# A change to a kernel

A Trainium2 kernel in raw Bass. Each change is traced through the code before it is run; then its result is given, and at the end why.

## The inputs

From the reference program:

~~~python
kernel_name = 'mk_decoder_preln_d2_seqx_r8_0cbc77'
~~~

The reference program's inputs, by name, type and shape:

~~~text
x: float32 [16, 128, 256]
ctx_2048: float32 [16, 128, 256]
L0_attn_w_q: float32 [256, 256]
L0_attn_w_k: float32 [256, 256]
L0_attn_w_v: float32 [256, 256]
L0_attn_w_o: float32 [256, 256]
L0_xattn_w: float32 [256]
L0_xattn_u: float32 [256]
L0_ffn_w1: float32 [704, 256]
L0_ffn_w2: float32 [704, 256]
L0_ffn_w3: float32 [256, 704]
L1_attn_Wq: float32 [256, 256]
L1_attn_Wk: float32 [64, 256]
L1_attn_Wv: float32 [64, 256]
L1_attn_Wo: float32 [256, 256]
L1_xattn_Wq: float32 [512, 256]
L1_xattn_Wk: float32 [256, 64]
L1_xattn_Wv: float32 [256, 64]
L1_xattn_Wsk: float32 [256, 64]
L1_xattn_Wsv: float32 [256, 64]
L1_xattn_Wo: float32 [256, 256]
L1_ffn_W_base: float32 [256, 256]
L1_ffn_b_base: float32 [256]
L1_ffn_A_s: float32 [256, 16]
L1_ffn_B_s: float32 [16, 256]
L1_ffn_A_r: float32 [6, 256, 16]
L1_ffn_B_r: float32 [6, 16, 256]
L1_ffn_W_router: float32 [256, 6]
L1_ffn_b_router: float32 [6]
~~~

## The kernel

This version passes the check below. Parts that the changes do not touch are left out, as marked.

~~~python
from contextlib import ExitStack
import numpy as np
import concourse.bass as bass
from concourse import mybir
F32 = mybir.dt.float32
F16 = mybir.dt.float16
BF16 = mybir.dt.bfloat16
ALU = mybir.AluOpType
ACT = mybir.ActivationFunctionType
AX = mybir.AxisListType
P = 128
NB = 16
C = 256
HID = 704
HPAD = 768
NE, RANK = 6, 16
MAGIC = 12582912.0
LN_EPS = 1e-5
BIG = -1e30
QSCALE8 = float(1.0 / np.sqrt(np.float32(8.0)))
def wait(eng, sem, value):
    if value > 0:
        eng.wait_ge(sem, value)
def wait_apart(eng, sem, value, scratch):
    eng.wait_ge(sem, value)
    eng.memset(scratch, 0.0)
def clear_semaphores(nc, sems):
    ids = sorted(x.num for x in sems)
    firsts = [n for n in ids if n - 1 not in ids]
    lasts = [n for n in ids if n + 1 not in ids]
    for first, last in zip(firsts, lasts):
        nc.gpsimd.sem_clear(range(first, last + 1))
    nc.all_engine_barrier()
class Net:
    pass
class Arena:
    def __init__(self, nc, offset, size):
        self.nc, self.at, self.end = nc, offset, offset + size
    def tile(self, name, shape, dt=F32):
        handle = self.nc.alloc_sbuf_tensor_at(name, shape, dt, offset=self.at)
        self.at += -(-int(np.prod(shape[1:])) * (2 if dt in (F16, BF16) else 4) // 32) * 32
        assert self.at <= self.end, (name, self.at, self.end)
        return handle
def order(text):
    out = []
    for word in text.split():
        shift = 0
        for sign in "+-":
            if sign in word:
                word, steps_away = word.split(sign)
                shift = int(sign + steps_away)
        name, _, arg = word.partition(".")
        out.append((name, int(arg or 0), shift))
    return out
ORDERS = {
# ... lines 56 to 111 left out
        DOWN-1 LORA-2 TR UP-2"""),
}
def setup_stage(nc, net, dram, arena, l0_vs):
    sums, mean, inv = arena.tile("abs_sums", [P, 7], F32), arena.tile("abs_means", [P, 7], F32), arena.tile("inv_means", [P, 7], F32)
    wa = arena.tile("w_attn_f32", [P, 2, 4 * C], F32)
    w12, w3 = arena.tile("w12_f32", [P, 2, 2, HPAD], F32), arena.tile("w3_f32", [P, 6, C], F32)
    masks = arena.tile("masks_f32", [P, 2, P], F32)
    ps = net.banks[0]
    s_wa, s_const, s_wf = net.sem("w_attn_loaded"), net.sem("const_loaded"), net.sem("w_ffn_loaded")
    s_zero, s_dve, s_tot, s_tern = net.sem("memory_begun"), net.sem("setup_dve_chain"), net.sem("totals_ready"), net.sem("w_attn_ternary")
    stage = Net()
    consts = [(net.ones[:], dram["ones"]), (net.ident16[:], dram["ident16"]), (net.ident[:], dram["ident"]), (masks[:], dram["masks"])]
    mats = [(wa[:, :, m * C:(m + 1) * C], net.w_l0[:, :, m * C:(m + 1) * C]) for m in range(4)]
    mats += [(w12[:, :, m, :], net.w12[:, :, m, :]) for m in range(2)] + [(w3[:], net.w3[:])]
    cleared = [l0_vs, net.hw] + net.mm
    ZEROED = 5 + len(cleared) + 2
    def turn(t):
        return clock("l0", NB, t)
    def sp_program(sp):
# ... lines 131 to 133 left out
        for dst, src in consts:
            sp.dma_start(dst, src).then_inc(s_const, 16)
        net.load_x(sp, 1)
        sp.wait_ge(s_zero, 3)
        loads = [(w12[:, :, 0, 0:HID], dram["w1"]), (w12[:, :, 1, 0:HID], dram["w2"]),
                 (w3[:, 0:5, :], dram["w3"][0:640].rearrange("(t p) n -> p t n", p=P)), (w3[0:64, 5, :], dram["w3"][640:704])]
        for k, (dst, src) in enumerate(loads):
            yield turn(LOADS[0] + LOADS[1] * k)
            sp.dma_start(dst, src).then_inc(s_wf, 16)
        for q in range(2, 4):
            yield turn(LOADS[0] + LOADS[1] * (2 + q))
            net.load_x(sp, q)
        for k, (dst, src) in enumerate(net.late_loads):
            yield turn(LOADS[2] + LOADS[3] * k)
            sp.dma_start(dst, src).then_inc(net.s_late, 16)
    def pool_program(pool):
        yield opening("l0")
# ... lines 151 to 162 left out
        for m in range(4, 7):
            for z in range(3):
# ... lines 165 to 167 left out
                cut = (lambda t: t[:, :, 256 * z:256 * z + 256]) if m < 6 else (lambda t: t[:, 2 * z:2 * z + 2, :])
                pool.tensor_scalar(cut(dst), cut(src), MAGIC, None, ALU.subtract).then_inc(net.s_ffn, 1)
    def dve_program(dve):
        yield turn(SETUP[0])
        done = [0]
        def chained(ins):
            done[0] += 1
            ins.then_inc(s_dve, 1)
        def abs_sum(m):
            chained(dve.tensor_reduce(sums[:, m:m + 1], mats[m][0], AX.XY, ALU.add, apply_absolute_value=True))
        def rounded(m):
            src = mats[m][0]
            chained(dve.tensor_scalar(src, src, inv[:, m:m + 1], 1.0, ALU.mult, ALU.min))
            dve.wait_ge(s_dve, done[0])
            chained(dve.tensor_scalar(src, src, -1.0, MAGIC, ALU.max, ALU.add))
# ... lines 183 to 191 left out
        for m in range(4):
            rounded(m)
        dve.tensor_copy(net.gain_l0[:, 1:4], mean[:, 1:4])
        chained(dve.tensor_scalar(net.gain_l0[:, 0:1], mean[:, 0:1], 0.25, None, ALU.mult))
        dve.wait_ge(s_const, 16 * len(consts))
        dve.tensor_copy(net.identb[:], net.ident[:])
        for dst, heads, m in ((net.cmask[:, 0], 4, 0), (net.cmask[:, 1], 4, 1)):
            ins = dve.tensor_copy(dst.rearrange("p (h k) -> p h k", k=P), masks[:, m].unsqueeze(1).to_broadcast([P, heads, P]))
        chained(ins)
        for m in range(4, 7):
            yield turn(SETUP[2] + SETUP[3] * (m - 4))
            if m == 4:
                dve.wait_ge(s_zero, 3)
                dve.wait_ge(s_wf, 4 * 16)
            abs_sum(m)
# ... lines 207 to 220 left out
    def pe_program(pe):
        yield opening("l0")
        pe.wait_ge(s_dve, 4)
        pe.wait_ge(s_const, 16 * len(consts))
        pe.matmul(ps[:, 0:4], net.ones[:], sums[:, 0:4], start=True, stop=True).then_inc(s_tot, 1)
        yield turn(SETUP[4] - 0.02)
        pe.wait_ge(s_dve, 19)
        pe.matmul(ps[:, 4:7], net.ones[:], sums[:, 4:7], start=True, stop=True).then_inc(s_tot, 1)
    def act_program(act):
        for m in range(4):
            yield turn(SETUP[1] + 0.04 * m)
            src, dst = mats[m]
            act.wait_ge(s_dve, 8 + 2 * m)
            act.activation(dst, src, ACT.Copy, bias=-MAGIC).then_inc(s_tern, 1)
    stage.programs = {"sp": sp_program, "pool": pool_program, "dve": dve_program, "act": act_program, "pe": pe_program}
    stage.left = {0: [(s_dve, 21)]}
    stage.s_zero, stage.s_dve, stage.s_const, stage.s_tern, stage.zeroed = s_zero, s_dve, s_const, s_tern, ZEROED
    return stage
SETUP, SPREAD, LOADS = (0.05, 0.12, 3.55, 0.5, 5.1), (6.2, 7.3, 0.66, 2.0), (1.3, 0.7, 4.4, 0.55, 14.2, 0.2)
PACE = {"l0": (0, 8, 8.0, 11.73), "mix": (150.0, 1.35, 15.88, 5.97), "l1a": (263.0, 1.53, 8.18, 15.58), "l1x": (441.5, 6.93, 13.05, 26.37), "moe": (677.0, 5.96, 4.55, 4)}
TIMES = {
# ... lines 242 to 278 left out
def clock(stage, n, turn):
    start, fill, pace, drain = PACE[stage]
    return start + fill * min(turn - 1, 0) + pace * min(max(turn - 1, 0), n - 1) + drain * max(turn - n, 0)
def pieces(stage, engine, n):
    words = ORDERS[stage, engine]
    shifts = [shift for _, _, shift in words]
    for it in range(-max(shifts), n - min(shifts)):
        for (name, arg, shift), part in zip(words, TIMES[stage, engine]):
            b = it + shift
            if 0 <= b < n:
                yield clock(stage, n, it + part), name, arg, b, b % 2
def opening(stage):
    return clock(stage, 2, -max(shift for (name, _), words in ORDERS.items() if name == stage for _, _, shift in words))
def merge(*programs):
    ahead = [(next(program), k, program) for k, program in enumerate(programs)]
    while ahead:
        ahead.sort(key=lambda entry: entry[:2])
        _, k, program = ahead.pop(0)
        time = next(program, None)
        if time is not None:
            ahead.append((time, k, program))
def take(pe, left, *banks):
    for bank in banks:
        for sem, value in left[bank]:
            pe.wait_ge(sem, value)
def prepare_windows(pool, net):
    at = [clock("l0", NB, LOADS[4] + LOADS[5] * k) for k in range(9)]
    yield at[0]
    pool.wait_ge(net.s_late, 16 * len(net.late_loads))
    pool.tensor_copy(net.xq0[:].rearrange("p (x e k) -> p x e k", e=2, k=64),
                     net.xwin[:, 0, 0:2, :].unsqueeze(1).to_broadcast([P, 4, 2, 64])).then_inc(net.s_fit, 1)
    for x in range(2):
        yield at[x + 1]
# ... lines 312 to 318 left out
    halves = [net.ident[:, 64 * j:64 * j + 64].unsqueeze(1).to_broadcast([P, 8, 64]) for j in range(2)]
    pool.tensor_tensor(net.identr[:].rearrange("p (r q) -> p r q", q=64), halves[0], halves[1], ALU.add).then_inc(net.s_fit, 1)
    yield at[7]
    pool.tensor_scalar(net.w_l1x_c[:, :, 0:256], net.w_l1x_c[:, :, 0:256], QSCALE8, None, ALU.mult).then_inc(net.s_fit, 1)
    yield at[8]
    pool.tensor_scalar(net.w_l1x_x[:, :, 64:320], net.w_l1x_x[:, :, 64:320], QSCALE8, None, ALU.mult).then_inc(net.s_fit, 1)
EVEN, ODD = 53 * 1024, 67 * 1024
FITTED = 9
def l0_stage(nc, net, dram, prev, arena, vs):
    def sb(name, shape, dt=F32):
        return arena.tile(f"l0_{name}", shape, dt)
    def sem(name):
        return net.sem(f"l0_{name}")
    X, D, NH, NC_ = net.X, 16, 16, 4
    stage = Net()
    banks = net.banks
    b_tail, b_qk, b_xv, b_s, b_st, b_ot = banks[0], banks[1], banks[2], banks[3:5], banks[5:7], banks[7]
    stats, mv, ve = sb("stats", [P, 6]), sb("mean_var", [P, 2, 2]), sb("var_eps", [P, 2, 1])
    rstd, nb = sb("rstd", [P, 2, 1]), sb("neg_mean_rstd", [P, 2, 1])
    xn, tq, xq = sb("xn", [P, 2, C]), sb("x_magic", [P, C]), sb("xq", [P, C], F16)
    amax, sc = sb("amax", [P, 2, 3]), sb("scales", [P, 2, 3])
    xt = sb("xT", [P, 2, P], F16)
    qs, ks = sb("q_stack", [P, 2, NH // 2, P], F16), sb("k_stack", [P, 2, NH // 2, P], F16)
    mm = net.mm[0]
    qt, kt = sb("qT", [P, 3, NH // 2, P], F16), sb("kT", [P, 3, NH // 2, P], F16)
    mt = sb("neg_maxT", [NH, P], F16)
    prob = sb("probs", [P, 8, 512])
    ots = sb("oT_raw", [P, 512])
    rden, o, to, oq = sb("rden", [P, NH]), sb("o", [P, C]), sb("o_magic", [P, C]), sb("oq", [P, C], F16)
    omax, so = sb("omax", [P, 3]), sb("o_scale", [P, 2])
    ot = sb("oT", [P, 2, P], F16)
    s_f1, s_nb = sem("ln_chain"), sem("rstd_neg_mean_ready")
# ... lines 351 to 355 left out
    s_s, s_max, s_mtp, s_mt = sem("scores_ready"), sem("max_done"), sem("maxT_in_psum"), sem("maxT_ready")
# ... lines 357 to 361 left out
    def twice(src):
        return src.rearrange("p (h d) -> p h d", d=D).unsqueeze(2).to_broadcast([P, NH, 2, D])
    def sp_program(sp):
        yield opening("l0") + 0.02
        for at, piece, c, b, bp in pieces("l0", "sp", NB):
            yield at
            if piece == "G":
                sp.wait_ge(s_hi, 2 * (b + 1))
                sp.wait_ge(s_lo2, 2 * (b + 1))
                wait(sp, s_st, (b - 2) * 2)
                sp.dma_start_transpose(qt[:, b % 3, :, :], qs[:, bp].rearrange("p x t -> p (x t)")).then_inc(s_bt[bp], 16)
                sp.dma_start_transpose(kt[:, b % 3, :, :], ks[:, bp].rearrange("p x t -> p (x t)")).then_inc(s_bt[bp], 16)
    def pool_program(pool):
        yield opening("l0") + 0.005
        pool.wait_ge(prev.s_zero, 5)
        for at, piece, c, b, bp in pieces("l0", "pool", NB):
# ... lines 378 to 388 left out
    def dve_program(dve):
        yield opening("l0")
        def quant_scale(step, src, s3):
            if step == 0:
                return dve.tensor_reduce(s3[:, 0:1], src, AX.X, ALU.max, apply_absolute_value=True)
            if step == 1:
                return dve.tensor_scalar(s3[:, 1:2], s3[:, 0:1], 1e-5, 1.0 / 127.0, ALU.max, ALU.mult)
            return dve.reciprocal(s3[:, 2:3], s3[:, 1:2])
        for at, piece, c, b, bp in pieces("l0", "dve", NB):
# ... lines 398 to 409 left out
            elif piece == "F1c":
                dve.wait_ge(s_f1, b * 3 + 2)
                dve.tensor_scalar(ve[:, bp, :], mv[:, bp, 1:2], LN_EPS, None, ALU.add).then_inc(s_f1, 1)
            elif piece == "F3b":
                dve.wait_ge(s_xn, b + 1)
# ... lines 415 to 420 left out
            elif piece == "F8s":
# ... lines 422 to 424 left out
                wait(dve, s_lo, 2 * (b - 1))
                dve.tensor_scalar(sc[:, bp, :], net.gain_l0[:, 0:3], amax[:, bp, 1:2], None, ALU.mult).then_inc(s_sc, 1)
            elif piece == "F8b":
                dve.wait_ge(s_hi, 2 * (b + 1))
# ... lines 429 to 432 left out
            elif piece == "S":
                if b == 0 and c == 0:
                    dve.wait_ge(prev.s_zero, prev.zeroed)
                if c == 0:
                    wait(dve, s_mtp, b)
                dve.wait_ge(s_s, 2 * b + c // 2 + 1)
                dve.tensor_reduce(mm[:, 4 * c:4 * c + 4], b_s[c % 2][:].rearrange("p (h k) -> p h k", k=P),
                                  AX.X, ALU.max, negate=True).then_inc(s_max, 1)
            elif piece == "T1":
                dve.wait_ge(s_t1, b + 1)
                dve.reciprocal(rden[:], tail[:, :, D]).then_inc(s_t3, 1)
            elif piece == "T1b":
                dve.wait_ge(s_t3, b * 5 + 1)
                wait(dve, s_oq, 2 * b - 1)
                dve.tensor_tensor(o[:].rearrange("p (y d) -> p y d", d=D), tail[:, :, 0:D],
                                  rden[:].unsqueeze(2).to_broadcast([P, NH, D]), ALU.mult).then_inc(s_t2, 1)
            elif piece == "T3":
                dve.wait_ge(s_t2, b + 1)
# ... lines 451 to 455 left out
            elif piece == "T3s":
                dve.wait_ge(s_t3, b * 5 + 4)
                dve.tensor_scalar(so[:, bp:bp + 1], net.gain_l0[:, 3:4], omax[:, 1:2], None, ALU.mult).then_inc(s_t3, 1)
            elif piece == "T5":
                dve.wait_ge(s_t3, b * 5 + 5)
# ... lines 461 to 463 left out
    def act_program(act):
        yield opening("l0")
        for at, piece, c, b, bp in pieces("l0", "act", NB):
# ... lines 467 to 479 left out
            elif piece == "F5":
                act.wait_ge(s_xtp, b + 1)
                wait(act, s_proj, b)
                act.copy(xt[:].rearrange("p a t -> p (a t)"), b_xv[:, 256:384].bitcast(F16)).then_inc(s_xt, 1)
            elif piece == "F8v":
                if b == 0:
# ... lines 486 to 498 left out
                dst = q_slots[bp][:, :, 0:2, :] if c == 0 else k_slots[bp][:, :, 0:4:2, :]
                act.activation(dst, twice(b_qk[:, 256 * c:256 * c + 256]), ACT.Copy,
                               scale=sc[:, bp, c:c + 1]).then_inc(s_hi, 1)
            elif piece == "M":
                act.wait_ge(s_mtp, b + 1)
                wait(act, s_st, 2 * b)
                act.copy(mt[:], b_s[0][0:NH, 0:64].bitcast(F16)).then_inc(s_mt, 1)
            elif piece == "ST":
                act.wait_ge(s_st, 2 * b + c // 2 + 1)
                wait(act, s_pv, b - 1)
                act.activation(prob[:, 4 * bp + c, :], b_st[c % 2][:], ACT.Exp).then_inc(s_exp, 1)
            elif piece == "OE":
                act.wait_ge(s_pv, b + 1)
                wait(act, s_t1, b)
                act.copy(ots[:], b_ot[:]).then_inc(s_oe, 1)
            elif piece == "T3d":
                act.wait_ge(s_t3, b * 5 + 4)
# ... lines 516 to 521 left out
            elif piece == "T4":
                act.wait_ge(s_t4, b + 1)
                wait(act, s_y, b)
                act.copy(ot[:].rearrange("p a t -> p (a t)"), b_tail[:, 0:128].bitcast(F16)).then_inc(s_ot, 1)
    def pe_program(pe):
        yield opening("l0")
        for at, piece, c, b, bp in pieces("l0", "pe", NB):
# ... lines 529 to 547 left out
            elif piece == "S":
                if b == 0 and c == 0:
                    pe.wait_ge(prev.s_dve, 16)
                if c == 0:
                    pe.wait_ge(s_bt[bp], 16 * b - 16 * bp + 32)
                    wait(pe, s_mt, b)
                wait(pe, s_max, b * NC_ + 2 * c)
                for j in range(2):
                    pe.matmul(b_s[j][:], net.identb[:], net.cmask[:, 0, :], start=True, stop=False, skip_group_check=True)
                for x in range(4):
                    for j in range(2):
                        rows = slice(64 * j, 64 * j + 64)
                        ins = pe.matmul(b_s[j][:, P * x:P * x + P], qt[rows, b % 3, 4 * c + x, :], kt[rows, b % 3, 4 * c + x, :],
                                        start=False, stop=x == 3, skip_group_check=True)
                ins.then_inc(s_s, 1)
            elif piece == "M":
                pe.wait_ge(s_max, (b + 1) * NC_)
                pe.transpose(b_s[0][:, 0:64].bitcast(F16), mm[:], net.ident16[:]).then_inc(s_mtp, 1)
            elif piece == "ST":
                wait(pe, s_exp, b * NC_ + 2 * c)
                for j in range(2):
                    pe.matmul(b_st[j][:], net.identb[:], net.cmask[:, 1, :], start=True, stop=False, skip_group_check=True)
                for x in range(4):
                    for j in range(2):
                        rows = slice(64 * j, 64 * j + 64)
                        pe.matmul(b_st[j][:, P * x:P * x + P], kt[rows, b % 3, 4 * c + x, :], qt[rows, b % 3, 4 * c + x, :],
                                  start=False, stop=False, skip_group_check=True)
                if c == 0:
                    pe.wait_ge(s_mt, b + 1)
                for j in range(2):
                    for x in range(4):
                        h = 8 * c + 4 * j + x
                        ins = pe.matmul(b_st[j][:, P * x:P * x + P], net.ident16[0:NH, h:h + 1].to_broadcast([NH, P]), mt[:],
                                        start=False, stop=x == 3, skip_group_check=True)
                ins.then_inc(s_st, 1)
            elif piece == "PV":
                pe.wait_ge(s_v, b + 1)
                pe.wait_ge(s_exp, (b + 1) * NC_)
                wait(pe, s_oe, b)
                for x in range(4):
# ... lines 588 to 617 left out
def l1a_stage(nc, net, dram, prev, before, arena):
    def sb(name, shape, dt=F32):
        return arena.tile(f"l1a_{name}", shape, dt)
    def sem(name):
        return net.sem(f"l1a_{name}")
    X, D, NS, MROW = net.X, 8, 8, 32
    banks = net.banks
    b_tail, b_proj, b_s, b_st, b_ot = banks[0], banks[1], banks[2:5], banks[5:7], banks[7]
# ... lines 626 to 630 left out
    vs, mm = net.v_l1a, net.mm[1]
    qt, kt = sb("qT", [P, 3, 16, P], F16), sb("kT", [P, 3, 4, P], F16)
    mt = sb("neg_maxT", [32, P], F16)
# ... lines 634 to 639 left out
    s_s, s_max, s_mtp, s_mt, s_md = sem("scores_ready"), sem("max_done"), sem("maxT_in_psum"), sem("maxT_ready"), sem("max_rows_written")
# ... lines 641 to 643 left out
    stage = Net()
    def slots(stack, p2):
        return stack[:, p2].rearrange("p x (j e) -> p (x j) e", j=2)[:, :, 0:32].rearrange("p y (t d) -> p y t d", d=D)
    q_slots, k_slots = [slots(qs, p2) for p2 in range(2)], [slots(ks, p2) for p2 in range(2)]
    def sp_program(sp):
        yield opening("l1a")
        for at, piece, c, b, bp in pieces("l1a", "sp", NB):
            yield at
            if piece == "G":
# ... lines 653 to 655 left out
                sp.dma_start_transpose(qt[:, b % 3, :, :], qs[:, bp].rearrange("p x t -> p (x t)")).then_inc(s_bt[bp], 16)
                sp.dma_start_transpose(kt[:, b % 3, :, :], ks[:, bp].rearrange("p x t -> p (x t)")).then_inc(s_bt[bp], 16)
            if piece == "M":
                sp.wait_ge(s_mt, b + 1)
                for j in range(2):
                    row = 64 * j + MROW
                    sp.dma_start(qt[row:row + 1, b % 3, :, :], mt[16 * j:16 * j + 16, :]).then_inc(s_md, 16)
    def pool_program(pool):
        yield opening("l1a")
        pool.wait_ge(before.s_x, NB)
        src_of = [pf[:, p2, 0:320].rearrange("p (h d) -> p h d", d=D) for p2 in range(2)]
        for at, piece, c, b, bp in pieces("l1a", "pool", NB):
# ... lines 668 to 698 left out
        for at, piece, c, b, bp in pieces("l1a", "dve", NB):
# ... lines 700 to 739 left out
        for at, piece, c, b, bp in pieces("l1a", "act", NB):
# ... lines 741 to 777 left out
        for at, piece, c, b, bp in pieces("l1a", "pe", NB):
# ... lines 779 to 857 left out
def l1x_stage(nc, net, dram, prev, before, arena):
    def sb(name, shape, dt=F32):
        return arena.tile(f"l1x_{name}", shape, dt)
    def sem(name):
        return net.sem(f"l1x_{name}")
    X, D, NS, MROW = net.X, 8, 8, 32
    banks = net.banks
    b_tail, b_proj, b_s, b_st, b_ot = banks[0], banks[1], banks[2:5], banks[5:7], banks[7]
# ... lines 866 to 870 left out
    vs, mm = net.v_stack[:].rearrange("p (c g e) -> p c g e", c=3, e=64), net.mm[2]
    qt, kt = sb("qT", [P, 3, 16, P], F16), sb("kT", [P, 3, 4, 4, 64], F16)
    mt = sb("neg_maxT", [32, P], F16)
# ... lines 874 to 879 left out
    s_s, s_max, s_mtp, s_mt, s_md = sem("scores_ready"), sem("max_done"), sem("maxT_in_psum"), sem("maxT_ready"), sem("max_rows_written")
# ... lines 881 to 884 left out
    def slots(stack, p2):
        return stack[:, p2].rearrange("p x (j e) -> p (x j) e", j=2)[:, :, 0:32].rearrange("p y (t d) -> p y t d", d=D)
# ... lines 887 to 890 left out
        def load_ctx(b, bp):
            src = dram["ctx_projected"][b]
            sp.dma_start(cp[:, bp, :], src[:, 0:320]).then_inc(s_ctx[bp], 16)
        sp.wait_ge(before.s_cps, 16 * NB)
        load_ctx(0, 0)
        for at, piece, c, b, bp in pieces("l1x", "sp", NB):
# ... lines 897 to 927 left out
        for at, piece, c, b, bp in pieces("l1x", "pool", NB):
# ... lines 929 to 944 left out
        for at, piece, c, b, bp in pieces("l1x", "dve", NB):
# ... lines 946 to 995 left out
    def act_program(act):
        yield opening("l1x")
        act.wait_ge(before.s_x, NB // 2)
        for p2 in range(2):
            act.wait_ge(prev.s_bt[p2], 16 * NB)
        for at, piece, c, b, bp in pieces("l1x", "act", NB):
            yield at
            if piece == "F5":
                act.wait_ge(s_xtp, b + 1)
                wait(act, s_proj, b)
                act.copy(xt[:].rearrange("p a t -> p (a t)"), b_proj[:, 0:256]).then_inc(s_xt, 1)
            elif piece == "V":
                act.wait_ge(s_lok, b + 1)
# ... lines 1009 to 1013 left out
            elif piece == "F8a":
# ... lines 1015 to 1022 left out
                else:
                    act.wait_ge(s_pf, b + 1)
                    src = pf[:, bp].rearrange("p (y d) -> p y d", d=D).unsqueeze(2).to_broadcast([P, 32, 2, D])
                    act.copy(q_slots[bp][:, :, 0:2, :], src).then_inc(s_hi, 1)
            elif piece == "M":
                act.wait_ge(s_mtp, b + 1)
                wait(act, s_md, 64 * b)
                act.copy(mt[:], b_s[2][0:32, 0:64].bitcast(F16)).then_inc(s_mt, 1)
            elif piece == "ST":
                act.wait_ge(s_st, b * 6 + c // 2 + 1)
                wait(act, s_pv, b * 2 + c // 6 - 1)
                act.activation(prob[:, c, :], b_st[c % 2][:], ACT.Exp).then_inc(s_exp, 1)
            elif piece == "OE":
                act.wait_ge(s_pv, b * 2 + c + 1)
                wait(act, s_t1, (b - 2) * 2 + c + 1)
                act.copy(ots[:, 2 * bp + c, :], b_ot[:]).then_inc(s_oe, 1)
            elif piece == "T4":
                act.wait_ge(s_t4, b + 1)
                wait(act, s_y, b)
                act.copy(ot[:].rearrange("p a t -> p (a t)"), b_tail[:, 0:256]).then_inc(s_ot, 1)
    def pe_program(pe):
        yield opening("l1x")
        pe.wait_ge(net.s_fit, FITTED)
        for at, piece, c, b, bp in pieces("l1x", "pe", NB):
# ... lines 1047 to 1063 left out
            elif piece == "S":
# ... lines 1065 to 1068 left out
                if c == 1:
                    wait(pe, s_mt, b)
                wait(pe, s_max, 12 * b + max(2 * c - 1, 0))
                z = 0 if c < 2 else 1
# ... lines 1073 to 1085 left out
            elif piece == "M":
                pe.wait_ge(s_max, 12 * (b + 1))
                pe.transpose(b_s[2][:, 0:64].bitcast(F16), mm[:], net.ident16[:]).then_inc(s_mtp, 1)
            elif piece == "ST":
                if c == 0:
                    pe.wait_ge(s_md, 64 * (b + 1))
                if b == 0 and c == 0:
                    take(pe, prev.left, 5, 6)
                wait(pe, s_exp, 12 * b + 2 * c)
                tiles = [(b_st[j], slice(64 * j, 64 * j + 64)) for j in range(2)]
                if c % 3 < 2:
                    s = 2 * (c // 3) + c % 3
                    for z in range(2):
                        for ps, rows in tiles:
                            pe.matmul(ps[:].rearrange("p (r z q) -> p r z q", r=4, z=2)[:, :, z, :], net.xkm[rows, z, :],
                                      net.identr[rows, 0:256].rearrange("p (r q) -> p r q", r=4), start=z == 0, stop=False,
                                      skip_group_check=True)
                    for ps, rows in tiles:
                        ins = pe.matmul(ps[:], kt[rows, b % 3, s, 0:2, :].rearrange("p x k -> p (x k)"),
                                        qt[rows, b % 3, 4 * s:4 * s + 4, :].rearrange("p r q -> p (r q)"),
                                        start=False, stop=True, skip_group_check=True)
                else:
                    for ps, rows in tiles:
                        pe.matmul(ps[:], net.xkm[rows, 2, :], net.identr[rows, :], start=True, stop=False,
                                  skip_group_check=True)
                    for x in range(2):
                        s = 2 * (c // 3) + x
                        for ps, rows in tiles:
                            ins = pe.matmul(ps[:, 256 * x:256 * x + 256], kt[rows, b % 3, s, 2:4, :].rearrange("p x k -> p (x k)"),
                                            qt[rows, b % 3, 4 * s:4 * s + 4, 64:P], start=False, stop=True,
                                            skip_group_check=True)
                ins.then_inc(s_st, 1)
            elif piece == "PV":
                if c == 0:
                    pe.wait_ge(s_v, b + 1)
# ... lines 1121 to 1159 left out
def mix_stage(nc, net, dram, prev, arena):
    NP, W, NM = NB // 2, 2 * P, HPAD // P
    def sb(name, shape, dt=F32):
        return arena.tile(f"mix_{name}", shape, dt)
    def sem(name):
        return net.sem(f"mix_{name}")
    X = net.X
# ... lines 1167 to 1205 left out
    def flat(t):
        return t.rearrange("p h t -> p (h t)")
# ... lines 1208 to 1212 left out
        for at, piece, c, i, ip in pieces("mix", "sp", NP):
# ... lines 1214 to 1232 left out
        def rstd_of(rstd, ve, done):
            pool.tensor_tensor(rstd, ve[:, :, 0], net.mhalf[:].to_broadcast([P, 2]), ALU.pow).then_inc(done, 1)
        def neg_mean_of(nb, mv, rstd, done):
            for c in range(2):
                ins = pool.tensor_scalar(nb[:, c:c + 1], mv[:, c, 0:1], rstd[:, c:c + 1], -1.0, ALU.mult, ALU.mult)
            ins.then_inc(done, 1)
        for at, piece, c, i, ip in pieces("mix", "pool", NP):
# ... lines 1240 to 1279 left out
        def norm_stats(sem, n, xb, stats, mv, ve, taken, pairs):
            dve.bn_stats(stats[:], xb).then_inc(sem, 1)
            wait(dve, taken, 2 * pairs)
            wait_apart(dve, sem, 3 * n + 1, net.dve_idle[:, 3:4])
            dve.bn_aggr(mv, stats[:]).then_inc(sem, 1)
            dve.wait_ge(sem, 3 * n + 2)
            dve.tensor_scalar(ve, mv[:, 1:2], LN_EPS, None, ALU.add).then_inc(sem, 1)
        for at, piece, c, i, ip in pieces("mix", "dve", NP):
# ... lines 1288 to 1337 left out
        for at, piece, c, i, ip in pieces("mix", "act", NP):
# ... lines 1339 to 1393 left out
        for at, piece, c, i, ip in pieces("mix", "pe", NP):
# ... lines 1395 to 1460 left out
def moe_stage(nc, net, dram, prev, before, arena):
    NL = RANK * (NE + 1)
    def sb(name, shape, dt=F32):
        return arena.tile(f"moe_{name}", shape, dt)
    def sem(name):
        return net.sem(f"moe_{name}")
    X = net.X
    b_x, b_d, b_t = net.banks[1], net.banks[2:4], net.banks[4]
    UP = P
# ... lines 1470 to 1484 left out
    def sp_program(sp):
        yield opening("moe")
        for at, piece, _, b, bp in pieces("moe", "sp", NB):
            yield at
            if piece == "UP":
                sp.wait_ge(s_o, b + 1)
                sp.dma_start(dram["out"][b], outb[:, bp, :]).then_inc(s_st[bp], 16)
    def stored(sp):
        for q in range(2):
            sp.wait_ge(s_st[q], 16 * NB // 2)
    def pool_program(pool):
        yield opening("moe")
        pool.wait_ge(before.s_x, NB)
        for at, piece, _, b, bp in pieces("moe", "pool", NB):
            yield at
            if piece == "LNc":
                pool.wait_ge(s_lnc, b * 3 + 3)
                pool.tensor_tensor(rstd[:, bp, :], ve[:, bp, :], net.mhalf[:], ALU.pow).then_inc(s_rstd, 1)
    def dve_program(dve):
        yield opening("moe")
        dve.wait_ge(before.s_x, NB)
        for at, piece, _, b, bp in pieces("moe", "dve", NB):
# ... lines 1507 to 1532 left out
            elif piece == "GATEb":
                dve.wait_ge(s_g2, 8 * b + 2)
                dve.tensor_scalar(gate[:], eg[:], rs[:], None, ALU.mult).then_inc(s_g2, 1)
            elif piece == "GATEc":
                other = gate[:].unsqueeze(1).to_broadcast([P, NE, NE])
# ... lines 1538 to 1554 left out
            elif piece == "LORA":
# ... lines 1556 to 1558 left out
                dve.tensor_tensor(hw[:, RANK:NL].rearrange("p (e r) -> p e r", r=RANK),
                                  down[:, RANK:NL].rearrange("p (e r) -> p e r", r=RANK),
                                  sel[:].unsqueeze(2).to_broadcast([P, NE, RANK]), ALU.mult).then_inc(s_hw, 1)
            elif piece == "UP":
                dve.wait_ge(s_up, b + 1)
                wait(dve, s_st[bp], 8 * b - 8 * bp)
                dve.tensor_tensor(outb[:, bp, :], down[:, UP:UP + C], xb, ALU.add).then_inc(s_o, 1)
    def act_program(act):
        yield opening("moe")
        act.wait_ge(before.s_x, NB)
        for at, piece, _, b, bp in pieces("moe", "act", NB):
            yield at
            if piece == "TR":
                act.wait_ge(s_tr, b + 1)
                wait(act, s_d, b)
                act.copy(xt[:].rearrange("p a t -> p (a t)"), b_x[:, 0:C]).then_inc(s_xt, 1)
            elif piece == "LOGIT":
                act.wait_ge(s_lg, b + 1)
                act.activation(eg[:], lg[:], ACT.Exp, bias=nmx[:], accum_out=sm[:]).then_inc(s_eg, 1)
            elif piece == "LORA":
                act.wait_ge(s_ht, b + 1)
                wait(act, s_up, b)
                act.copy(hwt[:], b_t[:, 0:P]).then_inc(s_hwt, 1)
    def pe_program(pe):
        yield opening("moe")
        for at, piece, _, b, bp in pieces("moe", "pe", NB):
# ... lines 1585 to 1611 left out
            elif piece == "UP":
                pe.wait_ge(s_hwt, b + 1)
                pe.matmul(b_d[bp][:, UP:UP + C], hwt[:], net.b_moe[:], start=False, stop=True,
                          skip_group_check=True).then_inc(s_up, 1)
    stage.stored = stored
    stage.programs = {"sp": sp_program, "pool": pool_program, "dve": dve_program, "act": act_program, "pe": pe_program}
    return stage
def build(nc, dram):
    with ExitStack() as ctx:
        net = Net()
        def sb(name, shape, dt=F32):
            return ctx.enter_context(nc.sbuf_tensor(name, shape, dt))
        base = -(-nc.sbuf_base // 32) * 32
        sb("stage_memory", [P, (EVEN + ODD) // 4])
        net.X = sb("x_residual", [P, NB * C])
        net.ident, net.identb, net.ident16 = sb("ident", [P, P]), sb("ident_bf16", [P, P], BF16), sb("ident_f16", [P, P], F16)
        net.cmask = sb("causal_masks", [P, 2, 512], BF16)
        net.xwin = sb("windows_f32", [P, 2, 4, 64])
        net.xq0, net.xq1 = sb("window_begin", [P, 512], BF16), sb("window_end", [P, 448], BF16)
        net.xkm, net.identr = sb("window_of_keys", [P, 3, P], BF16), sb("ident_repeated", [P, 512], BF16)
        net.ones, net.mhalf, net.limit = sb("ones", [P, P]), sb("minus_half", [P, 1]), sb("exponent_limit", [P, 1])
        net.rope_c, net.rope_s = sb("rope_cos", [P, 40, 8]), sb("rope_sin", [P, 40, 8])
        net.w_l0, net.gain_l0 = sb("w_l0_ternary", [P, 2, 4 * C], F16), sb("gain_l0", [P, 4])
        net.w12, net.w3 = sb("w12_ternary", [P, 2, 2, HPAD], F16), sb("w3_ternary", [P, HPAD // P, C], F16)
        net.w_l1a, net.wo_l1a = sb("w_l1a", [P, 2, 384]), sb("wo_l1a", [P, 2, C])
        net.w_l1x_c, net.w_l1x_x, net.wo_l1x = sb("w_l1x_ctx", [P, 2, 384]), sb("w_l1x_x", [P, 2, 384]), sb("wo_l1x", [P, 2, C])
        net.wkv_wu = sb("wkv_w_u", [P, 4])
        net.w_moe, net.b_moe = sb("w_moe", [P, 2, RANK * (NE + 1) + NE + C]), sb("b_moe", [P, C])
        net.router_b, net.tri6 = sb("router_bias", [P, NE]), sb("lower_index", [P, NE, NE])
        net.dve_idle, net.dve_idle2 = sb("dve_idle", [P, 5]), sb("dve_idle2", [P, 2])
        net.q_stack, net.k_stack = sb("q_stack", [P, 4096], F16), sb("k_stack", [P, 3072], F16)
        net.v_stack, net.v_l1a = sb("v_ones", [P, 1536]), sb("l1a_v_ones", [P, 3, 8, 32])
        net.mm = [sb(f"{name}_neg_max", [P, P], F16) for name in ("l0", "l1a", "l1x")]
        net.hw = sb("moe_low_rank", [P, P])
        sems = []
        def sem(name):
            sems.append(ctx.enter_context(nc.semaphore(name)))
            return sems[-1]
        net.sem = sem
        net.s_x = [sem(name) for name in ("x_loaded0", "x_loaded1", "x_loaded2", "x_loaded3")]
        net.s_late, net.s_fit, net.s_ffn = sem("late_loads_done"), sem("stacks_and_windows_fitted"), sem("ffn_ternary")
        net.late_loads = [(net.wkv_wu[:], dram["wkv_wu"]), (net.rope_c[:], dram["rope_c"]), (net.rope_s[:], dram["rope_s"]),
                          (net.w_l1a[:], dram["w_l1a"]), (net.wo_l1a[:], dram["wo_l1a"]),
                          (net.w_l1x_c[:], dram["w_l1x_c"]), (net.w_l1x_x[:], dram["w_l1x_x"]), (net.wo_l1x[:], dram["wo_l1x"]),
                          (net.w_moe[:], dram["w_moe"]), (net.b_moe[:], dram["b_moe"]),
                          (net.q_stack[:], dram["q_begin"]), (net.k_stack[:], dram["k_begin"]), (net.v_stack[:], dram["v_begin"]),
                          (net.v_l1a[:].rearrange("p c g e -> p (c g e)"), dram["v_begin"][:, 0:768]),
                          (net.router_b[:], dram["router_b"]), (net.tri6[:], dram["tri6"]), (net.xwin[:], dram["xwin"])]
        def load_x(sp, q):
            sp.dma_start(net.X[:, q * 4 * C:(q + 1) * 4 * C].rearrange("p (b c) -> p b c", c=C),
                         dram["x"][4 * q:4 * q + 4].rearrange("b p c -> p b c")).then_inc(net.s_x[q], 16)
        net.load_x = load_x
        net.banks = [ctx.enter_context(nc.psum_tensor(f"bank{i}", [P, 512], F32)) for i in range(8)]
        even = Arena(nc, base, EVEN)
        l0_vs = even.tile("l0_v_ones", [P, 3, 16, 32])
# ... lines 1667 to 1676 left out
        def _(sp):
            merge(*[stage.programs["sp"](sp) for stage in stages])
            moe.stored(sp)
        @block.gpsimd
        def _(pool):
            merge(*[stage.programs["pool"](pool) for stage in stages], prepare_windows(pool, net))
        @block.vector
        def _(dve):
            merge(*[stage.programs["dve"](dve) for stage in stages])
        @block.scalar
        def _(act):
            merge(*[stage.programs["act"](act) for stage in stages])
        @block.tensor
        def _(pe):
            merge(*[stage.programs["pe"](pe) for stage in stages])
def shape_constants():
    eye = np.eye(P, dtype=np.float32)
    t = np.arange(P)
    masked = np.float32(BIG)
    cmask = np.where(t[None, :] <= t[:, None], np.float32(0), masked)
    delta = t[:, None] - t[None, :]
    win = [np.where((delta >= 0) & (delta < w), np.float32(0), masked) for w in (32, 64)]
    keys = ((0, 0), (1, 0), (1, 64), (0, 64))
    xwin = np.stack([np.stack([win[e][64 * z:64 * z + 64, k:k + 64] for e, k in keys], 1) for z in range(2)], 1)
    xwin = np.concatenate([xwin, xwin], 0)
    masks = np.stack([cmask, cmask.T], 1)
    inv_freq = (1.0 / np.float32(10000.0) ** (np.arange(0, 8, 2, dtype=np.float32) / np.float32(8))).astype(np.float32)
    freqs = np.outer(t.astype(np.float32), inv_freq).astype(np.float32)
    cos, sin = np.cos(freqs).astype(np.float32), np.sin(freqs).astype(np.float32)
    qk = np.concatenate([np.full(32, QSCALE8, np.float32), np.ones(8, np.float32)])[None, :, None]
    rope_c = np.concatenate([cos, cos], 1)[:, None, :] * qk
    rope_s = np.concatenate([-sin, sin], 1)[:, None, :] * qk
    slopes = np.power(2.0, -8.0 * np.arange(32, dtype=np.float32) / 32).astype(np.float32)
    def parts(a):
        out = []
        for _ in range(3):
            h = a.astype(np.float16)
            out.append(h)
            a = (a - h.astype(np.float64))
        return np.stack(out, -1)
# ... lines 1717 to 1738 left out
def kernel(**inputs):
# ... lines 1740 to 1742 left out
    def half(w):
        return w.reshape(2, P, -1).transpose(1, 0, 2)
    def q_order(w):
        return w.reshape(-1, 4, 2, 4, 8).transpose(0, 1, 3, 2, 4).reshape(-1, C)
    def o_order(w):
        return w.reshape(2, 4, 4, 8, C).transpose(0, 2, 1, 3, 4).reshape(C, C)
# ... lines 1749 to 1769 left out
    dram = {k[:-3]: nc.dram_tensor(k, v.shape, mybir.dt.from_np(v.dtype), kind="ExternalInput").ap()
            for k, v in arrays.items()}
    dram["out"] = nc.dram_tensor("out_dram", (NB, P, C), F32, kind="ExternalOutput").ap()
    dram["ctx_projected"] = nc.dram_tensor("ctx_projected", (NB, P, 384), F32).ap()
# ... lines 1774 to 1776 left out
~~~

## The check

Each version is built for the chip and then run in the instruction-level simulator with its race detector on. The run must end, and the outputs must be finite and agree with the reference within bounds. A version can fail by a data race, a semaphore race, a deadlock, NaN or inf, wrong values, a read of memory that it has not written, or a refusal by the build. The simulator fills memory that was never written with NaN and refuses most reads of bytes that still belong to an earlier tile. The race detector takes semaphore waits and drains, with what follows from them, as order. Queue order serves between TensorE's matmuls and transposes, except in the row-tile case below; on another engine it does not order a compute instruction's write after an earlier compute instruction's read, whatever the distance. It also counts as data races, when nothing orders them, two engines on one PSUM bank and 32-partition quadrant, reads included; two matmuls from different row tiles of one tiling mode into one bank and quadrant; and two Pool instructions in which different Q7 cores both read or both write the same 16 partitions, the cores being counted from each operand's start partition. A wait on an engine's compute instruction covers its earlier compute instructions. Most reads of SBUF or PSUM bytes last written under another tensor's name are refused, padding included.

## Change 1, to the kernel above

~~~diff
--- before.py
+++ after.py
@@ -115,7 +115,7 @@
     sums, mean, inv = arena.tile("abs_sums", [P, 7], F32), arena.tile("abs_means", [P, 7], F32), arena.tile("inv_means", [P, 7], F32)
     wa = arena.tile("w_attn_f32", [P, 2, 4 * C], F32)
     w12, w3 = arena.tile("w12_f32", [P, 2, 2, HPAD], F32), arena.tile("w3_f32", [P, 6, C], F32)
-    masks = arena.tile("masks_f32", [P, 2, P], F32)
+    masks = arena.tile("masks_f32", [P, 640], F32)
     ps = net.banks[0]
     s_wa, s_const, s_wf = net.sem("w_attn_loaded"), net.sem("const_loaded"), net.sem("w_ffn_loaded")
     s_zero, s_dve, s_tot, s_tern = net.sem("memory_begun"), net.sem("setup_dve_chain"), net.sem("totals_ready"), net.sem("w_attn_ternary")
@@ -195,9 +195,7 @@
         chained(dve.tensor_scalar(net.gain_l0[:, 0:1], mean[:, 0:1], 0.25, None, ALU.mult))
         dve.wait_ge(s_const, 16 * len(consts))
         dve.tensor_copy(net.identb[:], net.ident[:])
-        for dst, heads, m in ((net.cmask[:, 0], 4, 0), (net.cmask[:, 1], 4, 1)):
-            ins = dve.tensor_copy(dst.rearrange("p (h k) -> p h k", k=P), masks[:, m].unsqueeze(1).to_broadcast([P, heads, P]))
-        chained(ins)
+        chained(dve.tensor_copy(net.cmask[:], masks[:]))
         for m in range(4, 7):
             yield turn(SETUP[2] + SETUP[3] * (m - 4))
             if m == 4:
@@ -341,7 +339,10 @@
     qs, ks = sb("q_stack", [P, 2, NH // 2, P], F16), sb("k_stack", [P, 2, NH // 2, P], F16)
     mm = net.mm[0]
     qt, kt = sb("qT", [P, 3, NH // 2, P], F16), sb("kT", [P, 3, NH // 2, P], F16)
-    mt = sb("neg_maxT", [NH, P], F16)
+    mt = sb("neg_maxT", [P, P], F16)
+    halves = slice(0, 64), slice(64, P)
+    triangle = [net.cmask[:, 64 * m:64 * m + 64] for m in range(2)]
+    placed = [[net.cmask[:, P * (1 + 2 * m + z):P * (2 + 2 * m + z)] for z in range(2)] for m in range(2)]
     prob = sb("probs", [P, 8, 512])
     ots = sb("oT_raw", [P, 512])
     rden, o, to, oq = sb("rden", [P, NH]), sb("o", [P, C]), sb("o_magic", [P, C]), sb("oq", [P, C], F16)
@@ -436,7 +437,7 @@
                 if c == 0:
                     wait(dve, s_mtp, b)
                 dve.wait_ge(s_s, 2 * b + c // 2 + 1)
-                dve.tensor_reduce(mm[:, 4 * c:4 * c + 4], b_s[c % 2][:].rearrange("p (h k) -> p h k", k=P),
+                dve.tensor_reduce(mm[:, 64 * (c % 2) + 4 * (c // 2):64 * (c % 2) + 4 * (c // 2) + 4], b_s[c % 2][:].rearrange("p (h k) -> p h k", k=P),
                                   AX.X, ALU.max, negate=True).then_inc(s_max, 1)
             elif piece == "T1":
                 dve.wait_ge(s_t1, b + 1)
@@ -502,7 +503,7 @@
             elif piece == "M":
                 act.wait_ge(s_mtp, b + 1)
                 wait(act, s_st, 2 * b)
-                act.copy(mt[:], b_s[0][0:NH, 0:64].bitcast(F16)).then_inc(s_mt, 1)
+                act.copy(mt[:], b_s[0][:, 0:64].bitcast(F16)).then_inc(s_mt, 1)
             elif piece == "ST":
                 act.wait_ge(s_st, 2 * b + c // 2 + 1)
                 wait(act, s_pv, b - 1)
@@ -552,8 +553,11 @@
                     pe.wait_ge(s_bt[bp], 16 * b - 16 * bp + 32)
                     wait(pe, s_mt, b)
                 wait(pe, s_max, b * NC_ + 2 * c)
-                for j in range(2):
-                    pe.matmul(b_s[j][:], net.identb[:], net.cmask[:, 0, :], start=True, stop=False, skip_group_check=True)
+                for z in range(2):
+                    for j in range(2):
+                        pe.matmul(b_s[j][:].rearrange("p (h z n) -> p h z n", h=4, z=2)[:, :, z, :], placed[0][z][halves[j], :],
+                                  triangle[0][halves[j], :].unsqueeze(1).to_broadcast([64, 4, 64]), start=z == 0, stop=False,
+                                  skip_group_check=True)
                 for x in range(4):
                     for j in range(2):
                         rows = slice(64 * j, 64 * j + 64)
@@ -565,8 +569,11 @@
                 pe.transpose(b_s[0][:, 0:64].bitcast(F16), mm[:], net.ident16[:]).then_inc(s_mtp, 1)
             elif piece == "ST":
                 wait(pe, s_exp, b * NC_ + 2 * c)
-                for j in range(2):
-                    pe.matmul(b_st[j][:], net.identb[:], net.cmask[:, 1, :], start=True, stop=False, skip_group_check=True)
+                for z in range(2):
+                    for j in range(2):
+                        pe.matmul(b_st[j][:].rearrange("p (h z n) -> p h z n", h=4, z=2)[:, :, z, :], placed[1][z][halves[j], :],
+                                  triangle[1][halves[j], :].unsqueeze(1).to_broadcast([64, 4, 64]), start=z == 0, stop=False,
+                                  skip_group_check=True)
                 for x in range(4):
                     for j in range(2):
                         rows = slice(64 * j, 64 * j + 64)
@@ -574,11 +581,11 @@
                                   start=False, stop=False, skip_group_check=True)
                 if c == 0:
                     pe.wait_ge(s_mt, b + 1)
-                for j in range(2):
-                    for x in range(4):
-                        h = 8 * c + 4 * j + x
-                        ins = pe.matmul(b_st[j][:, P * x:P * x + P], net.ident16[0:NH, h:h + 1].to_broadcast([NH, P]), mt[:],
-                                        start=False, stop=x == 3, skip_group_check=True)
+                for x in range(4):
+                    for j in range(2):
+                        row = 64 * j + 4 * c + x
+                        ins = pe.matmul(b_st[j][:, P * x:P * x + P], net.ident16[halves[j], row:row + 1].to_broadcast([64, P]),
+                                        mt[halves[j], :], start=False, stop=x == 3, skip_group_check=True)
                 ins.then_inc(s_st, 1)
             elif piece == "PV":
                 pe.wait_ge(s_v, b + 1)
@@ -1092,26 +1099,27 @@
                 if b == 0 and c == 0:
                     take(pe, prev.left, 5, 6)
                 wait(pe, s_exp, 12 * b + 2 * c)
-                tiles = [(b_st[j], slice(64 * j, 64 * j + 64)) for j in range(2)]
+                tiles = [(b_st[j][64 * u:64 * u + 64, :], slice(64 * j, 64 * j + 64), slice(64 * u, 64 * u + 64))
+                         for u in range(2) for j in range(2)]
                 if c % 3 < 2:
                     s = 2 * (c // 3) + c % 3
                     for z in range(2):
-                        for ps, rows in tiles:
-                            pe.matmul(ps[:].rearrange("p (r z q) -> p r z q", r=4, z=2)[:, :, z, :], net.xkm[rows, z, :],
+                        for ps, rows, keys in tiles:
+                            pe.matmul(ps.rearrange("p (r z q) -> p r z q", r=4, z=2)[:, :, z, :], net.xkm[rows, z, keys],
                                       net.identr[rows, 0:256].rearrange("p (r q) -> p r q", r=4), start=z == 0, stop=False,
                                       skip_group_check=True)
-                    for ps, rows in tiles:
-                        ins = pe.matmul(ps[:], kt[rows, b % 3, s, 0:2, :].rearrange("p x k -> p (x k)"),
+                    for ps, rows, keys in tiles:
+                        ins = pe.matmul(ps, kt[rows, b % 3, s, 0:2, :].rearrange("p x k -> p (x k)")[:, keys],
                                         qt[rows, b % 3, 4 * s:4 * s + 4, :].rearrange("p r q -> p (r q)"),
                                         start=False, stop=True, skip_group_check=True)
                 else:
-                    for ps, rows in tiles:
-                        pe.matmul(ps[:], net.xkm[rows, 2, :], net.identr[rows, :], start=True, stop=False,
+                    for ps, rows, keys in tiles:
+                        pe.matmul(ps, net.xkm[rows, 2, keys], net.identr[rows, :], start=True, stop=False,
                                   skip_group_check=True)
                     for x in range(2):
                         s = 2 * (c // 3) + x
-                        for ps, rows in tiles:
-                            ins = pe.matmul(ps[:, 256 * x:256 * x + 256], kt[rows, b % 3, s, 2:4, :].rearrange("p x k -> p (x k)"),
+                        for ps, rows, keys in tiles:
+                            ins = pe.matmul(ps[:, 256 * x:256 * x + 256], kt[rows, b % 3, s, 2:4, :].rearrange("p x k -> p (x k)")[:, keys],
                                             qt[rows, b % 3, 4 * s:4 * s + 4, 64:P], start=False, stop=True,
                                             skip_group_check=True)
                 ins.then_inc(s_st, 1)
@@ -1625,7 +1633,7 @@
         sb("stage_memory", [P, (EVEN + ODD) // 4])
         net.X = sb("x_residual", [P, NB * C])
         net.ident, net.identb, net.ident16 = sb("ident", [P, P]), sb("ident_bf16", [P, P], BF16), sb("ident_f16", [P, P], F16)
-        net.cmask = sb("causal_masks", [P, 2, 512], BF16)
+        net.cmask = sb("causal_masks", [P, 640], BF16)
         net.xwin = sb("windows_f32", [P, 2, 4, 64])
         net.xq0, net.xq1 = sb("window_begin", [P, 512], BF16), sb("window_end", [P, 448], BF16)
         net.xkm, net.identr = sb("window_of_keys", [P, 3, P], BF16), sb("ident_repeated", [P, 512], BF16)
@@ -1693,13 +1701,23 @@
     eye = np.eye(P, dtype=np.float32)
     t = np.arange(P)
     masked = np.float32(BIG)
-    cmask = np.where(t[None, :] <= t[:, None], np.float32(0), masked)
+    h = np.arange(64)
+    triangle = np.where(h[None, :] <= h[:, None], np.float32(0), masked)
+    after, before = triangle.copy(), triangle.T.copy()
+    after[63], before[0] = masked, masked
+    placed = np.zeros((2, 2, 64, P), np.float32)
+    for z in range(2):
+        for i in range(64):
+            placed[0, z, i, 64 * z + i] = i < 63
+            placed[1, z, i, 64 * z + i] = i > 0
+    placed[0, 1, 63, 0:64] = placed[1, 0, 0, 64:P] = 1.0
     delta = t[:, None] - t[None, :]
     win = [np.where((delta >= 0) & (delta < w), np.float32(0), masked) for w in (32, 64)]
     keys = ((0, 0), (1, 0), (1, 64), (0, 64))
     xwin = np.stack([np.stack([win[e][64 * z:64 * z + 64, k:k + 64] for e, k in keys], 1) for z in range(2)], 1)
     xwin = np.concatenate([xwin, xwin], 0)
-    masks = np.stack([cmask, cmask.T], 1)
+    masks = np.concatenate([after, before] + [placed[m, z] for m in range(2) for z in range(2)], 1)
+    masks = np.concatenate([masks, masks], 0)
     inv_freq = (1.0 / np.float32(10000.0) ** (np.arange(0, 8, 2, dtype=np.float32) / np.float32(8))).astype(np.float32)
     freqs = np.outer(t.astype(np.float32), inv_freq).astype(np.float32)
     cos, sin = np.cos(freqs).astype(np.float32), np.sin(freqs).astype(np.float32)
~~~

### Trace

1. The hunks in order.
- Setup tile `masks` goes from [P, 2, P] to [P, 640] F32.
- The two head-broadcast copies become one `chained(dve.tensor_copy(net.cmask[:], masks[:]))`.
- - l0 `mt` becomes [P, P] F16, and the slices `halves` and the views `triangle` and `placed` of `net.cmask` are added.
- The DVE max goes to other columns of `mm`.
- The ACT copy to `mt` takes all 128 partitions of bank 3.
- The S masks (banks 3, 4) and ST masks (banks 5, 6) become four K=64 matmuls each.
- The ST max matmuls become K=64, in row tile j.
- l1x ST (banks 5, 6) splits its output by key half u.
- `net.cmask` becomes [P, 640] BF16, and `shape_constants` builds new `masks`.

2. Space. `masks` costs 2560 B instead of 1024. The setup tiles sum to 96 + 8192 + 12288 + 6144 + 2560 = 29280 B. The l0 tiles alone take over 52000 B of EVEN's 54272, so setup cannot share that arena with them, and ODD has 68608 B. `mt` stays at 256 B per partition, since only its partition count grows. `net.cmask` shrinks from 2048 to 1280 B. The arena assertion holds.

3. Does the semaphore count of the setup chain move? The old loop made two copies and called `chained(ins)` once; the new line calls it once. ACT waits `8 + 2 * m`, so the count is 14 after `rounded(3)`, 15 after the gain and 16 after the cmask copy. `pe.wait_ge(prev.s_dve, 16)` at S with b=0, c=0 is that copy. The three abs sums bring it to 19, which `pe.wait_ge(s_dve, 19)` names. The copy itself follows `dve.wait_ge(s_const, 16 * len(consts))`, so the source has landed. It is an SBUF to SBUF cast of 640 elements on VectorE, legal there.

4. Layout of the constant. `after` and `before` are 64 columns each and four `placed` blocks are 128 each: 64 + 64 + 512 = 640. Two stacked copies give (128, 640). `triangle[m]` is 64m to 64m+64. `placed[0][0]` is 128:256, `placed[0][1]` 256:384, `placed[1][0]` 384:512, `placed[1][1]` 512:640. This matches the concatenation order (m, z). Rows 64 to 127 repeat rows 0 to 63, so both halves read the same values.

5. Does the S mask equal the causal one? The output for half z at query q and key 64z+n is the sum over i of placed[0,z,i,q]·after[i,n].
- q=0, z=0: i=0 gives after[0], zero at n=0 only.
- q=63, z=0: i=63 is not placed, so zero everywhere, as needed.
- q=10, z=1: `placed[0, 1, 63, 0:64]` picks after[63], all masked.
- q=100, z=0: nothing is placed, so zero. q=100, z=1: i=36 gives after[36]. q=127: zero.

All are right. Products of 0 and -1e30 are zero, never NaN.

6. The same for ST, with keys on partitions. before[i,n] is 0 for i <= n, and row 0 is overwritten as masked.
- k=0, z=0: i=0 is excluded by `i > 0`, so zero for all queries; right.
- k=5, z=0: before[5], masked for n < 5. k=5, z=1: nothing, allowed.
- k=64 to 127, z=0: `placed[1, 0, 0, 64:P]` gives the masked row.
- k=64, z=1: zero; k=127, z=1: before[63], open at n=63 only.

The values agree with cmask.T.

7. Written bits in banks 3 to 6. z=0 has `start=True` and writes the columns `[:, :, 0, :]` on all four quadrants. The Trainium skill's PSUM page says such a matmul clears the bits of the whole 2 KiB bank on the quadrants it writes, and a later one without the flag overwrites where a bit is clear. z=1 with `start=False` therefore overwrites its 256 columns and sets them. The four score matmuls over `P * x:P * x + P` then add everywhere. No stale sum survives.

8. Row tiles. Mask, score and max matmuls of bank j all have their operands in `halves[j]` or `rows`, so bank 3 or 5 sees row tile 0 and bank 4 or 6 sees row tile 64. Before a new group, S waits `s_max` at 4b + 2c and ST waits `s_exp` at 4b + 2c, by which the readers of both banks are done. The K=128 transpose into bank 3 waits `s_max` at 4(b+1), and the following S c=0 waits `s_mt` at b, an ACT copy after that transpose. The order is by semaphore, not queue alone.

9. Columns of `mm`. DVE c=0 writes 0:4, c=1 writes 64:68, c=2 writes 4:8, c=3 writes 68:72. After the transpose these are rows 0–3, 64–67, 4–7, 68–71. PE at c=1, j=1, x=2 reads row 64 + 4 + 2 = 70, which is DVE c=3 (bank 4, second S group), item 2; correct. At c=0, j=0, x=0 it is row 0. `net.ident16[halves[j], row:row + 1]` has its one at partition row, inside that half.

10. Do rows 8–63 and 72–127 of `mt` hold written data? `net.mm` is in `cleared`, and DVE waits `prev.zeroed` before its first write. The transpose already read the whole of `mm[:]`, and the unused columns keep the memset value. `act.copy(mt[:], b_s[0][:, 0:64].bitcast(F16))` writes all 128 rows, from 128 partitions that the transpose wrote. Zero weights meet finite numbers.

11. The wider ACT read touches quadrants 1 to 3 of bank 3. DVE's last read there is inside `s_max` at 4(b+1), ahead of the transpose; PE's next write follows `s_mt`. The write of `mt` waits `s_st` at 2b, so the readers of batch b-1 are done; ST waits `s_mt` at b+1 at c=0. No open pair.

12. l1x ST. Tiles are (u, j) = (0,0), (0,1), (1,0), (1,1); the output is partitions 64u to 64u+64 of bank 5+j, the stationary is 64 columns `keys`, the row tile 64j. Start partitions 0 and 64 are legal tile positions. For c=0, z=0 each tile clears only its own two quadrants and z=1 overwrites the other columns; the score matmul adds on 512 columns. For c=2 the mask with `start=True` covers all 512 columns and both x halves add. Selecting stationary columns `keys` yields just output rows 64u to 64u+64, so the values are unchanged; the flattened kt slice is [64, 128] before `[:, keys]`, in range.

13. Can the column tiles race? The PSUM page lets different column tiles use one bank on disjoint partitions; it forbids different row tiles. Bank 5+j has only row tile j. `ins` is the last matmul (u=1, j=1), and the tensor engine page states that matmuls complete in program order, so `s_st` covers all four before ACT reads. Reuse waits `s_exp` at 12b + 2c.

14. Left out: the l1a PE lines and the rest of `shape_constants`. Whether either still indexes `net.cmask` with three dimensions, or uses the removed name `cmask`, cannot be told. `net.identb` is still written, so any remaining reader has its data. The later owner of the added 1536 B of the setup arena is also not visible; l0 runs between, and its first S waits for the copy that reads `masks`.

15. Weighing. No step leaves a fault. The riskiest new access is the K=64 max matmul reading all of `mt`, closed by `act.copy(mt[:], b_s[0][:, 0:64].bitcast(F16))` over a cleared `mm`. The split-column ST in l1x is next, closed by one row tile per bank. The forecast is that the version will pass, with the unseen users of `cmask` as the remaining doubt.

Verdict before the run: it passes the check (chance of passing: 83 in 100).

### Result

The version passed the check.

## Why change 1 passed

A near version failed with a data race:

~~~text
PsumBankConflict: PSUM bank conflict (core 0): PE WRITE(bank3) and the earlier PE WRITE(bank3) both use PSUM bank 3, partitions 0-31, and nothing orders them: the earlier instruction is PE instruction #14 and engine PE is only synchronized with PE instructions through #9. PSUM collision: two Tensor Engine matmuls from different row tiles (stationary operands at SBUF partitions 0 and 64, tiling mode 64x128) write the same PSUM bank quadrant (partitions 0-127 and 0-127) without ordering. The PE array runs different row tiles of one tiling mode concurrently; on trn2 this is NRT error 1004 (PSUM_COLLISION) at 4 or more fp32 columns per matmul and silently wrong sums at 1-2 columns.
[cut]
~~~

From that version to this one (the hunks that bear on the fault; 4 others are left out):

~~~diff
--- before.py
+++ after.py
@@ -344,4 +342,6 @@
     mt = sb("neg_maxT", [P, P], F16)
     halves = slice(0, 64), slice(64, P)
+    triangle = [net.cmask[:, 64 * m:64 * m + 64] for m in range(2)]
+    placed = [[net.cmask[:, P * (1 + 2 * m + z):P * (2 + 2 * m + z)] for z in range(2)] for m in range(2)]
     prob = sb("probs", [P, 8, 512])
     ots = sb("oT_raw", [P, 512])
@@ -554,8 +554,9 @@
                     wait(pe, s_mt, b)
                 wait(pe, s_max, b * NC_ + 2 * c)
-                for t in range(2):
+                for z in range(2):
                     for j in range(2):
-                        rows = halves[j ^ t]
-                        pe.matmul(b_s[j][:], net.identb[rows, :], net.cmask[rows, 0, :], start=t == 0, stop=False, skip_group_check=True)
+                        pe.matmul(b_s[j][:].rearrange("p (h z n) -> p h z n", h=4, z=2)[:, :, z, :], placed[0][z][halves[j], :],
+                                  triangle[0][halves[j], :].unsqueeze(1).to_broadcast([64, 4, 64]), start=z == 0, stop=False,
+                                  skip_group_check=True)
                 for x in range(4):
                     for j in range(2):
@@ -569,8 +570,9 @@
             elif piece == "ST":
                 wait(pe, s_exp, b * NC_ + 2 * c)
-                for t in range(2):
+                for z in range(2):
                     for j in range(2):
-                        rows = halves[j ^ t]
-                        pe.matmul(b_st[j][:], net.identb[rows, :], net.cmask[rows, 1, :], start=t == 0, stop=False, skip_group_check=True)
+                        pe.matmul(b_st[j][:].rearrange("p (h z n) -> p h z n", h=4, z=2)[:, :, z, :], placed[1][z][halves[j], :],
+                                  triangle[1][halves[j], :].unsqueeze(1).to_broadcast([64, 4, 64]), start=z == 0, stop=False,
+                                  skip_group_check=True)
                 for x in range(4):
                     for j in range(2):
@@ -1700,5 +1702,14 @@
     t = np.arange(P)
     masked = np.float32(BIG)
-    cmask = np.where(t[None, :] <= t[:, None], np.float32(0), masked)
+    h = np.arange(64)
+    triangle = np.where(h[None, :] <= h[:, None], np.float32(0), masked)
+    after, before = triangle.copy(), triangle.T.copy()
+    after[63], before[0] = masked, masked
+    placed = np.zeros((2, 2, 64, P), np.float32)
+    for z in range(2):
+        for i in range(64):
+            placed[0, z, i, 64 * z + i] = i < 63
+            placed[1, z, i, 64 * z + i] = i > 0
+    placed[0, 1, 63, 0:64] = placed[1, 0, 0, 64:P] = 1.0
     delta = t[:, None] - t[None, :]
     win = [np.where((delta >= 0) & (delta < w), np.float32(0), masked) for w in (32, 64)]
~~~

The rule is in the PSUM skill page and repeated by the message: two matmuls from different row tiles of one tiling mode may not write one bank and quadrant unordered, and TensorE queue order does not serve there.

The riskiest place is the K=64 mask in S and ST. A 128-row mask cut into 64-row pieces invites summing both halves into one bank. The near version did so: `rows = halves[j ^ t]` gives bank 3 (j=0) `halves[0]` at t=0 and `halves[1]` at t=1. The message reports bank 3 written from stationary partitions 0 and 64 in mode 64x128; it numbers only the earlier instruction (#14), so the pair is likely these two masks of the first S.

Here both passes of S use `placed[0][z][halves[j], :]` and `triangle[0][halves[j], :]`, and ST the same with index 1; z picks a column half, never a row tile. Scores use `rows = slice(64 * j, 64 * j + 64)`. In the S and ST of l0, banks 3 and 5 thus see only row tile 0 from K=64 matmuls, banks 4 and 6 only 64. The constants make this possible: 64 contraction rows, with `placed[0, 1, 63, 0:64] = placed[1, 0, 0, 64:P] = 1.0` for the fully masked blocks, carry the whole causal mask. Before the change the mask was one K=128 matmul per bank.

On a chip. No chip run of this version is shown, and a pass in the simulator leaves that open.

The trace in hindsight. The forecast was right. Step 8 decided it: each bank keeps one row tile for mask, score and max matmuls, with semaphore waits between groups. Steps 5 to 7 show that 64 rows suffice for the mask and that the flagless z=1 pass overwrites its cleared columns. Recounted against the code: 29280 B, chain value 16 at the mask copy, row 70 from DVE c=3, and the l1x tiles. Step 14 rested on left-out lines; the pass settles that no unseen user of `cmask` or later owner of the setup bytes breaks the check. Step 10 relied on the memset of `net.mm`, whose line is left out.

To carry over. When a K=128 matmul is split into K=64 pieces, list for each PSUM bank the start partition of every stationary operand written into it; two row tiles of one mode in one bank and quadrant need a semaphore wait or an explicit drain between them.
